# A change to a kernel

A Trainium2 kernel in raw Bass. Each change is traced through the code before it is run; then its result is given, and at the end why.

## The inputs

From the reference program:

~~~python
kernel_name = 'mk_adj_preln_d2_adj_128_8f1b4a'
~~~

The reference program's inputs, by name, type and shape:

~~~text
x: float32 [16, 1024, 128]
adj: float32 [1024, 1024]
L0_gnn_weight: float32 [128, 128]
L0_gnn_bias: float32 [128]
L1_gnn_w3_w: float32 [128, 256]
L1_gnn_w3_b: float32 [128]
L1_gnn_u3_w: float32 [128, 128]
L1_gnn_u3_b: float32 [128]
L1_gnn_w4_w: float32 [128, 256]
L1_gnn_w4_b: float32 [128]
L1_gnn_w5_w: float32 [128, 256]
L1_gnn_w5_b: float32 [128]
L1_gnn_u5_w: float32 [128, 128]
L1_gnn_u5_b: float32 [128]
~~~

## The kernel

This version passes the check below. Parts that the changes do not touch are left out, as marked.

~~~python
import concourse.bass as bass
from concourse import mybir
from contextlib import ExitStack
def gnn_kernel(nc, x, adj, w0, b0, w3, b3, u3, c3, w4, b4, w5, b5, u5, c5, out):
    F32 = mybir.dt.float32
    F16 = mybir.dt.float16
    I32 = mybir.dt.int32
    ACT = mybir.ActivationFunctionType
    ALU = mybir.AluOpType
    BATCHES, NODES, D = x.shape
    P = 128
    BLOCKS = NODES // P
    HALF = NODES // 2
    HB = BLOCKS // 2
    GROUPS = BATCHES // 4
    STEPS = 5
    END = STEPS - 1
# ... lines 18 to 21 left out
    STEP_ORDER = (K_A0, K_S1, K_S2, K_A1, K_S3, K_B1, K_S4)
# ... lines 23 to 27 left out
    PLACE = {K_A0: 0, K_A1: 1, K_B1: 3, K_S2: 4, K_S4: 5, K_S3: 6, K_S1: 7}
    QUARTERS = (0, 3, 2, 1)
    POS = {0: 0, 3: 1, 2: 2, 1: 3}
    SIDES = (slice(0, 4, 3), slice(1, 3))
# ... lines 32 to 37 left out
    NEWTON_STEPS = 3
    MOMENT_OPS = 6 + 4 * NEWTON_STEPS
# ... lines 40 to 45 left out
    with ctx:
# ... lines 47 to 52 left out
        def sem(name):
            return ctx.enter_context(nc.semaphore(name))
# ... lines 55 to 98 left out
        END_PARTS = ((slice(0, 2), slice(2, 4)), (slice(0, 8, 4), slice(2, 8, 5)))
        xr = [sb(f"xr{k}", [P, 2 * BLOCKS, D])[:, :, :] for k in range(3)]
        xr.append(area[:, 3, :, :].rearrange("p q n -> p (q n)").rearrange("p (b d) -> p b d", d=D))
        ysc = sb("ysc", [P, 2 * BLOCKS, D])
# ... lines 103 to 116 left out
        rstd = two("rstd", [P, 2 * BLOCKS])
        var_eps = two("var_eps", [P, 2 * BLOCKS])
        newton = two("newton", [P, 2 * BLOCKS])
        shift = two("shift", [P, 2 * BLOCKS])
# ... lines 121 to 126 left out
        END_BANK = {0: ps_u[0], 3: ps_u[1], 2: ps_u[2], 1: ps_a}
# ... lines 128 to 156 left out
        turned_hi = [sem(f"turned_hi{k}") for k in range(KS)]
        turned_lo = [sem(f"turned_lo{k}") for k in range(KS)]
        end_hi_in = [sem(f"end_hi_in{k}") for k in range(2)]
        end_lo_in = [sem(f"end_lo_in{k}") for k in range(2)]
        first_in = [[sem(f"first_in{s}{k}") for k in range(2)] for s in range(2)]
        prod_done = sem("prod_done")
        r_done = sem("r_done")
        z_done = sem("z_done")
        v_done = sem("v_done")
        l0_done = sem("l0_done")
        end_done = sem("end_done")
        minus_done = sem("minus_done")
        last_hi_in = [sem(f"last_hi_in{q}") for q in range(4)]
        last_lo_in = [sem(f"last_lo_in{q}") for q in range(4)]
        last_part_done = sem("last_part_done")
        kept_done = sem("kept_done")
        moved_done = sem("moved_done")
        last_h_done = sem("last_h_done")
        evac_done = sem("evac_done")
        m_hi_done = sem("m_hi_done")
        h16_hi_done = sem("h16_hi_done")
        s16_hi_done = sem("s16_hi_done")
        r_ready = sem("r_ready")
        z_ready = sem("z_ready")
        rh_hi_done = sem("rh_hi_done")
# ... lines 182 to 187 stand in the diff
        s_done = sem("s_done")
        s16_lo_done = sem("s16_lo_done")
        rh_done = sem("rh_done")
        rh_lo_done = sem("rh_lo_done")
        diff_done = sem("diff_done")
        zdiff_done = sem("zdiff_done")
        h_ready = sem("h_ready")
        x1_ready = sem("x1_ready")
        out_lo_ready = sem("out_lo_ready")
        out_ready = sem("out_ready")
        stats_done = [sem(f"stats_done{layer}") for layer in range(2)]
        n_sum_done = [sem(f"n_sum_done{layer}") for layer in range(2)]
        n_lo_done = [sem(f"n_lo_done{layer}") for layer in range(2)]
        h_first_done = sem("h_first_done")
        x_biased = [sem(f"x_biased{k}") for k in range(2)]
        moment_asked = sem("moment_asked")
        moment_op = [sem(f"moment_op{layer}") for layer in range(2)]
        def quarter(t, q):
            return t[:, HB * q:HB * (q + 1), :]
        def flat(t):
            return t.rearrange("p b d -> p (b d)")
        def rows(t, b0_, k0):
            return t[:, b0_:b0_ + HB, :].rearrange("p b (q k) -> p b q k", k=BLOCKS)[:, :, :, k0:k0 + HB]
        A11, A12 = rows(adj_in, 0, 0), rows(adj_in, 0, HB)
        A21, A22 = rows(adj_in, HB, 0), rows(adj_in, HB, HB)
# ... lines 213 to 243 left out
        def n_layer(p, slot):
            return 2 * p + slot
# ... lines 246 to 265 left out
        def moments(e, p, layer, slot):
            n, op = n_layer(p, slot), moment_op[layer]
            c = MOMENT_OPS * n
            st, v, t, r, g = stats[slot], var_eps[slot], newton[slot], rstd[slot], gap[slot]
# ... lines 270 to 273 left out
            e.tensor_tensor(mean[slot][:, :], st[:, :, 1], st[:, :, 4], op=ALU.add)
            e.tensor_tensor(g[:, :], st[:, :, 1], st[:, :, 4], op=ALU.subtract)
            e.tensor_tensor(v[:, :], st[:, :, 2], st[:, :, 5], op=ALU.add).then_inc(op, 1)
# ... lines 277 to 279 left out
            e.tensor_scalar(v[:, :], v[:, :], 1.0 / D, EPS, ALU.mult, ALU.add).then_inc(op, 1)
# ... lines 281 to 283 left out
            e.tensor_tensor(v[:, :], v[:, :], g[:, :], op=ALU.add).then_inc(op, 1)
            wait_apart(4)
            e.tensor_scalar(r[:, :].bitcast(I32), v[:, :].bitcast(I32), -0.5, RSQRT_GUESS, ALU.mult, ALU.add)
            e.tensor_scalar(g[:, :], v[:, :], 0.5, None, ALU.mult).then_inc(op, 1)
            for k in range(NEWTON_STEPS):
# ... lines 289 to 294 left out
                e.tensor_scalar(t[:, :], t[:, :], -last_by, 1.5 * last_by, ALU.mult, ALU.add).then_inc(op, 1)
                e.wait_ge(op, c + 4 * k + 8)
                e.tensor_tensor(r[:, :], r[:, :], t[:, :], op=ALU.mult).then_inc(op, 1)
            e.wait_ge(op, c + MOMENT_OPS - 1)
            e.tensor_tensor(shift[slot][:, :], mean[slot][:, :], r[:, :], op=ALU.mult).then_inc(op, 1)
        def opening_moments(dve, slot):
            n, op = n_layer(0, slot), moment_op[1]
            c = MOMENT_OPS * n
            st, v, t, r, m = stats[slot], var_eps[slot], newton[slot], rstd[slot], mean[slot]
            dve.wait_ge(stats_done[1], n + 1)
            dve.tensor_tensor(t[:, :], st[:, :, 1], st[:, :, 4], op=ALU.subtract)
            dve.tensor_tensor(v[:, :], st[:, :, 2], st[:, :, 5], op=ALU.add)
            dve.tensor_tensor(m[:, :], st[:, :, 1], st[:, :, 4], op=ALU.add).then_inc(op, 1)
            dve.wait_ge(op, c + 1)
            dve.tensor_scalar(v[:, :], v[:, :], 1.0 / D, EPS, ALU.mult, ALU.add)
# ... lines 310 to 312 left out
            dve.tensor_tensor(v[:, :], v[:, :], t[:, :], op=ALU.add).then_inc(op, 1)
            dve.wait_ge(op, c + 3)
            dve.tensor_scalar(r[:, :].bitcast(I32), v[:, :].bitcast(I32), -0.5, RSQRT_GUESS, ALU.mult, ALU.add
                              ).then_inc(op, 1)
            for k in range(NEWTON_STEPS):
# ... lines 318 to 324 left out
                dve.scalar_tensor_tensor(out=r[:, :], in0=t[:, :], scalar=1.5 * last_by, in1=r[:, :], op0=ALU.add,
                                         op1=ALU.mult).then_inc(op, 1)
            dve.wait_ge(op, c + OPENING_OPS - 1)
            dve.scalar_tensor_tensor(out=shift[slot][:, :], in0=m[:, :], scalar=-0.5, in1=r[:, :], op0=ALU.mult,
                                     op1=ALU.mult).then_inc(op, MOMENT_OPS - OPENING_OPS + 1)
        def n_place_free(e, p, layer, slot, part):
            ks = ((K_A0, K_A1), (K_B1,), (K_S1, K_S2), (K_S3, K_S4))[part]
            if layer == 0 and slot == 1 and p > 0:
                e.wait_ge(prod_done, max(made(g_layer(p, 0), k, LAYER_ORDER) for k in ks))
            elif layer == 0 and p > 1:
                e.wait_ge(prod_done, KS * (g_step(p - 1, 0, 0) + 1))
                e.wait_ge(out_ready, 4 * (p - 1))
            elif layer == 0 and p > 0:
# ... lines 338 to 340 left out
            elif layer == 1 and slot == 0 and p > 0:
                e.wait_ge(prod_done, max(made(g_layer(p, 1), k, LAYER_ORDER) for k in ks))
            elif layer == 1 and slot == 1 and p > 0:
                e.wait_ge(prod_done, max(made(g_step(p - 1, END, 1), k) for k in ks))
            elif layer == 1 and slot == 1:
# ... lines 346 to 348 left out
        def _(sp):
            def batches(p, slot):
                return slice(4 * p + 2 * slot, 4 * p + 2 * slot + 2)
            def load_x(p, slot):
                n = n_layer(p, slot)
# ... lines 354 to 357 left out
                sp.dma_start(xr[n % 4].rearrange("p (n b) d -> p n (b d)", n=2),
                             x_dram[:, batches(p, slot), :]).then_inc(x_loaded[n % 4], 16)
            def store(p, slot):
                n = n_layer(p, slot)
                sp.wait_ge(out_ready, 2 * n + 2)
                sp.dma_start(out_dram[:, batches(p, slot), :],
                             xr[n % 4].rearrange("p (n b) d -> p n (b d)", n=2)
# ... lines 365 to 405 left out
            def turn_first(p, slot):
                n = n_layer(p, slot)
# ... lines 408 to 411 left out
                for q in range(4):
                    for done, source, dest in ((n_hi_done[1], ny_hi if in_ny(p, slot) else nx_hi, h16_hi[slot]),
                                               (n_lo_done[1], ny_lo if in_ny(p, slot) else nx_lo, h16_lo[slot])):
# ... lines 415 to 421 left out
            def layer(p, slot):
                if p == 0 and slot == 1:
                    turn_first(0, 0)
                elif slot == 1:
                    turn_end(p - 1, 0)
            def step(p, t, slot):
# ... lines 428 to 444 left out
                elif t == END:
                    turn(p, t - 1, 1, g)
                elif slot == 1:
                    turn(p, t, 0, g)
                elif t > 0:
                    turn(p, t - 1, 1, g)
            all_rounds(layer, step)
            n = n_layer(GROUPS - 1, 0)
            for k, batch in enumerate((1, 0)):
                sp.wait_ge(out_ready, 2 * n + 1 + k)
                sp.dma_start(out_dram[:, BATCHES - 4 + batch, :], xr[n % 4][:, BLOCKS * batch:BLOCKS * (batch + 1), :
                                                                            ].rearrange("p b d -> p (b d)")
                             ).then_inc(stored[n % 4], 16)
            n = n_layer(GROUPS - 1, 1)
            for q in QUARTERS:
                sp.wait_ge(out_ready, 2 * n + 1 + POS[q])
                sp.dma_start(out_dram[:, BATCHES - 2 + q // 2, (q % 2) * HB * D:(q % 2 + 1) * HB * D],
                             flat(quarter(xr[n % 4], q))).then_inc(stored[n % 4], 16)
# ... lines 463 to 465 left out
        def _(pool):
# ... lines 467 to 471 left out
            def scale_weights():
# ... lines 473 to 475 left out
                nc.gpsimd.tensor_scalar(w_max[:, 0:3], w_max[:, 0:3], m_inv[:, :], 1.0, ALU.mult, ALU.mult
                                        ).then_inc(w_op, 1)
                pool.wait_ge(w_op, 1)
                nc.gpsimd.tensor_scalar(w_max[:, 1:2], w_max[:, 1:2], w_max[:, 0:1], None, ALU.max)
                nc.gpsimd.tensor_scalar(w_max[:, 2:3], w_max[:, 2:3], w_max[:, 4:5], None, ALU.max
                                        ).then_inc(w_op, 1)
                pool.wait_ge(w_op, 2)
                nc.gpsimd.tensor_scalar(w_max[:, 1:2], w_max[:, 1:2], w_max[:, 3:4], None, ALU.max).then_inc(w_op, 1)
                pool.wait_ge(w_op, 3)
                nc.gpsimd.tensor_scalar(w_exp[:, :], w_max[:, 1:3].bitcast(I32), 1.0 / EXP_UNIT, LEAST_EXP,
                                        ALU.mult, ALU.max).then_inc(w_op, 1)
                pool.wait_ge(w_op, 4)
                nc.gpsimd.tensor_scalar(w_scale[:, :].bitcast(I32), w_exp[:, :], -EXP_UNIT,
                                        (254 + TOP_EXP) * EXP_UNIT, ALU.mult, ALU.add)
                nc.gpsimd.tensor_scalar(w_inv[:, :].bitcast(I32), w_exp[:, :], EXP_UNIT, -TOP_EXP * EXP_UNIT,
                                        ALU.mult, ALU.add).then_inc(w_op, 1)
                pool.wait_ge(w_op, 5)
                for w, by, also in ((WZR, GATES, m_inv[:, :]), (WR, GATES, m_inv[:, :]), (WV, CAND, m_inv[:, :]),
                                    (UZR, GATES, 1.0 / SCALE16), (UV, CAND, 1.0 / SCALE16)):
                    last = nc.gpsimd.tensor_scalar(w_raw[:, w, :], w_raw[:, w, :], w_scale[:, by:by + 1], also,
                                                   ALU.mult, ALU.mult)
                last.then_inc(w_scaled, 1)
            def bias_x(p, slot):
                n = n_layer(p, slot)
                pool.wait_ge(b0_in, 16)
# ... lines 501 to 511 stand in the diff
                for slot in range(2):
                    moments(pool, p, 0, slot)
                for slot in range(2):
                    bias_x(p, slot)
                for slot in range(2):
                    moments(pool, p, 1, slot)
        @block.tensor
        def _(pe):
            pe.wait_ge(ident_done, 2)
            def transpose_rows(k, js=range(HB)):
                for j in js:
                    unit = HB * T_RANK[k] + j
                    if k in T_SUMMED:
                        pe.wait_ge(t_sum_done, T_SUMMED[k])
                    else:
                        pe.wait_ge(adj_in_done[j + (HB if k in (K_Y12, K_S4) else 0)], 16)
                    if unit >= len(ps_adj):
                        pe.wait_ge(t_hi_done, unit - len(ps_adj) + 1)
                        pe.wait_ge(t_lo_done, unit - len(ps_adj) + 1)
                    for i in range(HB):
                        last = nc.tensor.transpose(ps_adj[unit % len(ps_adj)][:, i * P:(i + 1) * P],
                                                   T_ROWS[k][:, j, :, i], ident[:, :])
                    last.then_inc(adjT_done, 1)
            def transpose_weights():
                pe.wait_ge(w_scaled, 1)
                pe.wait_ge(t_lo_done, HB * (T_RANK[K_S1] + 1))
                pe.wait_ge(m_lo_done, 3)
                for k in range(1, 6):
                    last = nc.tensor.transpose((ps_v[1], ps_c)[k // 5][:, (k - 1) % 4 * D:((k - 1) % 4 + 1) * D],
                                               w_raw[:, k, :], ident[:, :])
                last.then_inc(wT_done, 1)
            def block_product(k, a_hi, a_lo, js=range(HB)):
                opens, o = k in OPENS, P_BANK[k]
                for j in js:
                    for n, (a, b) in enumerate(((a_hi, t_hi), (a_hi, t_lo), (a_lo, t_hi))):
                        last = nc.tensor.matmul(o[:, :], a[:, PLACE[k], j, :], b[:, k, j, :],
                                                start=(opens and j == 0 and n == 0), stop=(j == HB - 1 and n == 2),
                                                skip_group_check=not opens)
                if js[-1] == HB - 1:
                    last.then_inc(prod_done, 1)
            def bank_free(g, k):
                if g == 2 and k in (K_A0, K_A1):
                    pe.wait_ge(m_lo_done, 4 * g - (1 if k == K_A0 else 0))
                elif k == K_A0 and g > 0:
                    pe.wait_ge(m_lo_done, 4 * (g - 1) + 1 + POS[2])
                elif k == K_S1 and g > 0:
                    pe.wait_ge(c_done, 3 * g)
                elif k == K_S2:
                    pe.wait_ge(evac_done, 3 * g + 1)
                elif k == K_S3:
                    pe.wait_ge(evac_done, 3 * g + 2)
                elif k == K_B1:
                    pe.wait_ge(evac_done, 3 * g + 3)
                elif k == K_S4:
                    pe.wait_ge(c_done, 3 * g + 2)
            def direct_product(g, q):
# ... lines 568 to 570 left out
                elif g == 1:
                    pe.wait_ge(m_lo_done, DIRECT_RANK[q] + 2)
                batch = q // 2
                for half, k in enumerate(DIRECT[DIRECT_RANK[q]][1:]):
# ... lines 575 to 577 left out
                    pe.wait_ge(n_lo_done[0], 4 * g + 2 * batch + 2)
                    for j in range(HB):
                        for n, (a, b) in enumerate(((ny_hi, 0), (ny_hi, 1), (ny_lo, 0))):
                            last = nc.tensor.matmul(o[:, :], a[:, 4 * g + q - q % 2 + half, j, :],
                                                    t_block(b, k)[:, j, :], start=(half == 0 and j == 0 and n == 0),
                                                    stop=(half == 1 and j == HB - 1 and n == 2))
                last.then_inc(prod_done, KS - 3 if DIRECT_RANK[q] == 3 else 1)
            def split_count(n, k):
                return 4 * n + {K_A0: 1, K_A1: 1, K_B1: 2, K_S1: 3, K_S2: 3, K_S3: 4, K_S4: 4}[k]
            def layer_product(p, slot, k, js=range(HB)):
                n = n_layer(p, slot)
                if js[0] == 0:
                    bank_free(g_layer(p, slot), k)
                    pe.wait_ge(n_hi_done[0], split_count(n, k))
                    pe.wait_ge(n_lo_done[0], split_count(n, k))
# ... lines 593 to 601 left out
            def step_product(p, t, slot, k):
# ... lines 603 to 606 left out
                if t == 0:
                    n = n_layer(p, slot)
                    pe.wait_ge(n_hi_done[1], split_count(n, k))
                    pe.wait_ge(n_lo_done[1], split_count(n, k))
# ... lines 611 to 641 left out
            def layer_out(p, slot, q):
                g, n = g_layer(p, slot), n_layer(p, slot)
                pe.wait_ge(m_hi_done, 4 * g + (DIRECT_RANK if p == 0 else POS)[q] + 1)
                pe.wait_ge(m_lo_done, 4 * g + (DIRECT_RANK if p == 0 else POS)[q] + 1)
                for k in range(HB):
# ... lines 647 to 650 left out
                    last = nc.tensor.matmul(out_block, m_lo[:, q, c], w_hi[:, L0, :], start=False, stop=True)
                last.then_inc(l0_done, 1)
            def layer(p, slot):
# ... lines 654 to 670 left out
                elif p == 0:
# ... lines 672 to 694 left out
            def step(p, t, slot):
                g, s, before = g_step(p, t, slot), n_step(p, t, slot), layer_before(p, t, slot)
                step_product(p, t, slot, K_A0)
                if before is None:
                    v_product(s - 1, 2)
                    v_product(s - 1, 1)
                else:
# ... lines 702 to 704 left out
                    for q in QUARTERS[3:] if p == 0 and t == 0 else QUARTERS:
                        layer_out(*before, q)
# ... lines 707 to 720 left out
                if before is not None:
                    pe.wait_ge(x1_ready, 4 * n_layer(*before) + 4)
# ... lines 723 to 753 left out
            def turn_moved(q):
                pe.wait_ge(moved_done, POS[q] + 1)
                for k in range(HB):
                    c = slice(k * P, (k + 1) * P)
                    last = nc.tensor.matmul(END_BANK[q][:, c], cand[:, q, c], ident[:, :], start=False,
                                            stop=True, skip_group_check=True)
                last.then_inc(end_done, 1)
            def turn_state(q):
                pe.wait_ge(last_h_done, POS[q] + 1)
                for k in range(HB):
                    c = slice(k * P, (k + 1) * P)
                    last = nc.tensor.transpose(END_BANK[q][:, c], cand[:, q, c], ident[:, :])
                last.then_inc(end_done, 1)
# ... lines 767 to 773 left out
        def _(act):
# ... lines 775 to 790 left out
                                         ps_adj[unit % len(ps_adj)][:, :].rearrange("p (i q) -> p i q", q=P),
                                         ACT.Identity, scale=top_scale[:, 0:1]).then_inc(t_hi_done, 1)
            def round_weights():
                act.wait_ge(w0_in, 16)
                nc.scalar.activation(w_hi[:, L0, :], w_raw[:, L0, :], ACT.Identity, scale=top_scale[:, 1:2]
                                     ).then_inc(w_hi_done, 1)
            def round_turned_weights():
                act.wait_ge(wT_done, 1)
                nc.scalar.activation(w_hi[:, 1:5, :].rearrange("p k d -> p (k d)"), ps_v[1][:, :], ACT.Copy)
                nc.scalar.activation(w_hi[:, 5, :], ps_c[:, 0:D], ACT.Copy).then_inc(w_hi_done, 1)
            def ysc_free(p, layer, slot):
                if layer == 0 and slot == 0 and p > 0:
                    act.wait_ge(n_lo_done[1], 4 * n_layer(p - 1, 1) + 4)
                elif layer == 0 and slot == 1:
                    act.wait_ge(n_lo_done[0], 4 * n_layer(p, 0) + 4)
                elif layer == 1 and slot == 0:
                    act.wait_ge(n_lo_done[0], 4 * n_layer(p, 1) + 4)
                elif layer == 1 and slot == 1:
                    act.wait_ge(n_lo_done[1], 4 * n_layer(p, 0) + 4)
            def normalise(p, layer, slot, quarters=range(4)):
                n = n_layer(p, slot)
                act.wait_ge(moment_op[layer], MOMENT_OPS * (n + 1))
                if quarters[0] == 0:
                    ysc_free(p, layer, slot)
                source = xr[n % 4]
                for q in quarters:
# ... lines 817 to 823 stand in the diff
                dest8 = dest[:, :, :, :].rearrange("p k b d -> p k (b d)")
                if part < 2:
# ... lines 826 to 831 stand in the diff
                if layer == 0 and p == 0:
                    at = (slice(2 * part, 2 * part + 2), slice(4 * slot + 2 * part, 4 * slot + 2 * part + 2))
                nc.scalar.activation(dest8[:, at[1], :], rows4[:, at[0], :], ACT.Copy
                                     ).then_inc(n_hi_done[layer], 2 if layer == 0 and p == 0 else 1)
            def round_h(s, slot, side):
                act.wait_ge(h_ready, 2 * s + side + 1)
                nc.scalar.activation(h16_hi[slot][:, SIDES[side], :], h[slot][:, SIDES[side], :], ACT.Copy
                                     ).then_inc(h16_hi_done, 1)
            def round_s(p, t, slot, part):
                e = n_sum(p, t, slot)
                act.wait_ge(s_done, 4 * e + 2 * part + 2)
                for k in ((K_S1, K_S2), (K_S3, K_S4))[part]:
                    if e > 0:
                        act.wait_ge(turned_hi[k], 16 * e)
                if p > 0 and t == 0 and slot == 0:
                    act.wait_ge(out_ready, 4 * p - 2)
                nc.scalar.activation(s16_hi[:, 2 * part:2 * part + 2, :], state_sum[:, 2 * part:2 * part + 2, :],
                                     ACT.Copy).then_inc(s16_hi_done, 1)
            def evacuate(g, s, n, order=STEP_ORDER):
                k, q = ((K_A0, 0), (K_S2, 1), (K_S3, 3))[n]
                act.wait_ge(prod_done, made(g, k, order))
                if s > 0:
                    act.wait_ge(h_ready, 2 * (s - 1) + 1 + POS[q] // 2)
                if g > 2:
                    act.wait_ge(m_lo_done, 4 * (g - 1) + POS[q] + 1)
                nc.scalar.activation(m_sum[:, q, :], ps_a[:, :], ACT.Copy).then_inc(evac_done, 1)
            def round_m(g, q, order=STEP_ORDER):
                if g < 2:
                    if g == 1:
                        act.wait_ge(l0_done, POS[q] + 1)
                    act.wait_ge(prod_done, made_direct(g, q))
                    source = direct_bank(g, q)[:, :]
                elif q == 2:
                    act.wait_ge(prod_done, made(g, K_B1, order))
                    source = ps_a[:, :]
                else:
                    act.wait_ge(c_done, 3 * g + {0: 1, 3: 2, 1: 3}[q])
                    source = m_sum[:, q, :]
                nc.scalar.activation(m_hi[:, q, :], source, ACT.Copy, scale=M_SCALE).then_inc(m_hi_done, 1)
# ... lines 871 to 888 left out
            def layer(p, slot):
                g = g_layer(p, slot)
                if p == 0 and slot == 0:
                    normalise(0, 0, 0)
                    act.wait_ge(top_ready, 1)
                    round_rows(K_A0)
                    round_n(0, 0, 0, 0)
                    round_rows(K_A1)
                    round_n(0, 0, 0, 1)
                    round_rows(K_Y12)
                    round_rows(K_S4)
                    round_weights()
                    round_m(g, 0)
                    normalise(0, 0, 1, range(2))
                    round_m(g, 2)
                    round_n(0, 0, 1, 0)
                    round_rows(K_S1)
                    normalise(0, 0, 1, range(2, 4))
                    round_m(g, 3)
                    round_n(0, 0, 1, 1)
                    round_m(g, 1)
                    round_rows(K_S2)
                    round_turned_weights()
                    act.wait_ge(bias_done, 1)
                elif p == 0:
                    round_m(g, 0)
                    round_m(g, 2)
                    round_rows(K_S3)
# ... lines 917 to 923 stand in the diff
                    round_n(0, 1, 0, 2)
                else:
                    t, other = (END, 0) if slot == 1 else (END - 1, 1)
                    s = n_step(p - 1, t, other)
                    candidate(s, 3)
                    if slot == 1:
                        round_n(p, 0, 1, 3)
                    candidate(s, 2)
                    candidate(s, 1)
                    evacuate(g, s + 1, 0, LAYER_ORDER)
                    round_h(s, other, 0)
                    evacuate(g, s + 1, 1, LAYER_ORDER)
                    round_h(s, other, 1)
                    if slot == 0:
                        normalise(p, 0, 1, range(1))
                    evacuate(g, s + 1, 2, LAYER_ORDER)
                    round_m(g, 0, LAYER_ORDER)
                    round_m(g, 3, LAYER_ORDER)
                    if slot == 0:
                        normalise(p, 0, 1, range(1, 2))
                    round_m(g, 2, LAYER_ORDER)
                    if slot == 1:
                        normalise(p, 1, 0, range(2))
                    if slot == 0:
                        round_s(p - 1, t, other, 0)
                    round_m(g, 1, LAYER_ORDER)
                    if slot == 0:
                        round_s(p - 1, t, other, 1)
            def step(p, t, slot):
                g, s, before = g_step(p, t, slot), n_step(p, t, slot), layer_before(p, t, slot)
                first0, first1 = t == 0 and slot == 0, t == 0 and slot == 1
                if before is None:
# ... lines 956 to 959 left out
                    if steps_ahead(p, t, slot, 2, 1):
                        normalise(p + 1, 0, 0, range(1))
                    if steps_ahead(p, t, slot, 3, 0):
                        normalise(p + 1, 0, 0, range(2, 3))
                    if first0:
                        normalise(p, 1, 1, range(2))
                    if first1:
                        round_n(p, 1, 1, 3)
# ... lines 968 to 971 left out
                    if steps_ahead(p, t, slot, 2, 1):
                        normalise(p + 1, 0, 0, range(1, 2))
                    if steps_ahead(p, t, slot, 3, 0):
                        normalise(p + 1, 0, 0, range(3, 4))
                    if first0:
                        normalise(p, 1, 1, range(2, 3))
                    round_h(s - 1, 1 - slot, 1)
                    evacuate(g, s, 1)
                    if sums:
                        round_s(before_p, before_t, 1 - slot, 0)
                        round_s(before_p, before_t, 1 - slot, 1)
                    if first0:
                        round_n(p, 1, 1, 0)
                        normalise(p, 1, 1, range(3, 4))
                        round_n(p, 1, 1, 1)
                else:
                    if t == 0:
                        round_n(p, 1, 0, 3)
                    if t == END and slot == 0:
                        normalise(p + 1, 0, 1, range(2, 4))
                    if t == END and slot == 1:
                        round_n(p + 1, 1, 0, 0)
                        normalise(p + 1, 1, 0, range(2, 4))
                    evacuate(g, s, 0, order_of(p, t, slot))
                    if t == END and slot == 0:
                        round_n(p + 1, 0, 1, 0)
# ... lines 998 to 1022 stand in the diff
                sigmoid_z(s, 0)
                sigmoid_r(s, 2)
                if steps_ahead(p, t, slot, END, 1):
                    round_n(p + 1, 1, 0, 2)
                sigmoid_z(s, 3)
                sigmoid_r(s, 1)
                round_rh(s, 2)
                candidate(s, 0)
                round_rh(s, 1)
                if steps_ahead(p, t, slot, 3, 1):
                    round_n(p + 1, 0, 0, 2)
                if steps_ahead(p, t, slot, END, 0):
                    round_n(p + 1, 0, 1, 2)
                if first0:
                    round_n(p, 1, 1, 2)
                if steps_ahead(p, t, slot, END, 1):
                    round_n(p + 1, 1, 0, 3)
                sigmoid_z(s, 2)
                sigmoid_z(s, 1)
                if steps_ahead(p, t, slot, 3, 1):
                    round_n(p + 1, 0, 0, 3)
            act.sem_inc(evac_done, 6)
            all_rounds(layer, step)
            s = n_step(GROUPS - 1, END, 1)
            for q in (3, 2, 1):
                candidate(s, q)
        @block.vector
        def _(dve):
            def block_top(b):
                dve.wait_ge(adj_in_done[b], 16)
                last = nc.vector.tensor_reduce(block_max[:, b:b + 1], adj_in[:, b, :], axis=mybir.AxisListType.X,
                                               op=ALU.max, apply_absolute_value=True)
                if b == BLOCKS - 1:
                    last.then_inc(top_op, 1)
            def top_factors():
# ... lines 1058 to 1075 left out
                nc.vector.tensor_scalar(top_inv[:, :].bitcast(I32), top_exp[:, :], EXP_UNIT, -TOP_EXP * EXP_UNIT,
                                        ALU.mult, ALU.add).then_inc(top_op, 1)
                nc.vector.tensor_scalar(top_scale[:, :].bitcast(I32), top_exp[:, :], -EXP_UNIT,
                                        (254 + TOP_EXP) * EXP_UNIT, ALU.mult, ALU.add)
# ... lines 1080 to 1083 left out
            def sum_rows(k):
# ... lines 1085 to 1087 left out
                elif k == K_S2:
                    dve.wait_ge(t_sum_done, 1)
                    nc.vector.tensor_sub(t2_rows, A22, A11).then_inc(t_sum_done, 1)
                elif k == K_S3:
# ... lines 1092 to 1130 left out
            def statistics0(p, slot):
                n = n_layer(p, slot)
                source = xr[n % 4]
                dve.wait_ge(x_loaded[n % 4], 16 * (n // 4 + 1))
                for b in range(2 * BLOCKS):
                    last = nc.vector.bn_stats(stats[slot][:, b, :], source[:, b, :])
                last.then_inc(stats_done[0], 1)
            def layer_sum(p, slot):
                n = n_layer(p, slot)
                x1 = xr[n % 4]
                dve.wait_ge(x_biased[slot], 16 * (p + 1))
                def quarter_stats(q):
                    dve.wait_ge(x1_ready, 4 * n + POS[q] + 1)
                    for b in range(HB * q, HB * (q + 1)):
                        last = nc.vector.bn_stats(stats[slot][:, b, :], x1[:, b, :])
                    if POS[q] == 3:
                        last.then_inc(stats_done[1], 1)
                for k, q in enumerate(QUARTERS):
                    dve.wait_ge(l0_done, 4 * n + POS[q] + 1)
                    nc.vector.scalar_tensor_tensor(out=flat(quarter(x1, q)), in0=L_BANK[q][:, :], scalar=l0_inv[:, :],
                                                   in1=flat(quarter(x1, q)), op0=ALU.mult, op1=ALU.add
# ... lines 1152 to 1155 left out
            def rest_n(p, layer, slot, part):
                n, hi, lo = n_layer(p, slot), *((nx_hi, nx_lo) if layer == 1 and not in_ny(p, slot) else (ny_hi, ny_lo))
                rows4 = ysc[:, :, :].rearrange("p (q b) d -> p q (b d)", q=4)
                hi8 = hi[:, :, :, :].rearrange("p k b d -> p k (b d)")
                lo8 = lo[:, :, :, :].rearrange("p k b d -> p k (b d)")
                dve.wait_ge(n_hi_done[layer], 4 * n + (2 * part + 2 if layer == 0 and p == 0 else part + 1))
                n_place_free(dve, p, layer, slot, part)
                at = ((slice(0, 2), slice(0, 2)), (slice(3, 4), slice(3, 4)) if layer == 0 else
                      (slice(2, 4), slice(2, 4)), (slice(0, 4, 3), slice(4, 8, 3)), (slice(1, 3), slice(5, 7)))[part]
                if layer == 0 and p == 0:
                    at = (slice(2 * part, 2 * part + 2), slice(4 * slot + 2 * part, 4 * slot + 2 * part + 2))
                nc.vector.tensor_sub(lo8[:, at[1], :], rows4[:, at[0], :], hi8[:, at[1], :]
                                     ).then_inc(n_lo_done[layer], 2 if layer == 0 and p == 0 else 1)
            def sum_n(p, layer, slot, parts=range(2)):
                n, done = n_layer(p, slot), n_sum_done[layer]
                a0, a1, b0_, b1 = (flat(quarter(ysc, q)) for q in range(4))
                if 0 in parts:
                    dve.wait_ge(n_lo_done[layer], 4 * n + 2)
                    if layer == 0:
                        dve.wait_ge(y_ready[0], 4 * n + 4)
# ... lines 1176 to 1182 left out
            def first_h(p, slot, parts=range(2)):
                for k in parts:
                    part = (slice(None), slice(2 * k, 2 * k + 2), slice(None))
                    dve.wait_ge(first_in[slot][k], 4 * 16 * (p + 1))
                    nc.vector.tensor_add(h[slot][part], h16_hi[slot][part], h16_lo[slot][part]
                                         ).then_inc(h_first_done, 1)
# ... lines 1189 to 1193 left out
            def rest_m(g, q):
                dve.wait_ge(m_hi_done, 4 * g + (DIRECT_RANK if g < 2 else POS)[q] + 1)
                source = ps_a[:, :] if q == 2 else m_sum[:, q, :]
                if g < 2:
                    source = direct_bank(g, q)[:, :]
                nc.vector.scalar_tensor_tensor(out=m_lo[:, q, :], in0=source, scalar=M_SCALE, in1=m_hi[:, q, :],
                                               op0=ALU.mult, op1=ALU.subtract).then_inc(m_lo_done, 1)
            def new_state(s, slot, side):
                part = (slice(None), SIDES[side], slice(None))
                dve.wait_ge(cand_ready, 4 * s + 2 * side + 2)
                nc.vector.scalar_tensor_tensor(out=cand[part], in0=cand[part], scalar=SCALE16, in1=h[slot][part],
# ... lines 1205 to 1207 left out
                nc.vector.tensor_mul(cand[part], cand[part], z[part]).then_inc(zdiff_done, 1)
                dve.wait_ge(zdiff_done, 2 * s + side + 1)
                nc.vector.tensor_add(h[slot][part], h[slot][part], cand[part]).then_inc(h_ready, 1)
            def rest_h16(s, slot, side):
                part = (slice(None), SIDES[side], slice(None))
                dve.wait_ge(h16_hi_done, 2 * s + side + 1)
                nc.vector.tensor_sub(h16_lo[slot][part], h[slot][part], h16_hi[slot][part]).then_inc(h16_lo_done, 1)
            def sum_state(e, s, slot, k):
# ... lines 1216 to 1220 left out
                elif k == 1:
                    dve.wait_ge(s_done, 4 * e + 1)
                    nc.vector.tensor_sub(s2, s1, a0).then_inc(s_done, 1)
                elif k == 2:
# ... lines 1225 to 1228 left out
            def rest_s(e, part):
                two_of = (slice(None), slice(2 * part, 2 * part + 2), slice(None))
                dve.wait_ge(s16_hi_done, 2 * e + part + 1)
                for k in ((K_S1, K_S2), (K_S3, K_S4))[part]:
# ... lines 1233 to 1241 left out
            def output(p, slot, high, batch):
                n = n_layer(p, slot)
                x1 = xr[n % 4][:, BLOCKS * batch:BLOCKS * (batch + 1), :].rearrange("p (q b) d -> p q (b d)", q=2)
                part = (n16_hi if high else n16_lo)[slot][:, END_PARTS[slot][batch], :, :].rearrange("p q b d -> p q (b d)")
# ... lines 1246 to 1248 left out
                nc.vector.scalar_tensor_tensor(out=x1, in0=part, scalar=1.0 / SCALE16, in1=x1, op0=ALU.mult,
                                               op1=ALU.add).then_inc(out_ready if high else out_lo_ready, 1)
            def last_output(q, high, second):
                n = n_layer(GROUPS - 1, 0)
                x1 = quarter(xr[n % 4], q)
# ... lines 1254 to 1256 left out
                op = nc.vector.scalar_tensor_tensor(
                    out=x1, in0=(n16_hi if high else n16_lo)[0][:, END_PLACE[0][q], :, :], scalar=1.0 / SCALE16,
                    in1=x1, op0=ALU.mult, op1=ALU.add)
                if not second:
                    op.then_inc(last_part_done, 1)
                elif q in (1, 2):
# ... lines 1263 to 1275 left out
            def layer(p, slot):
                g = g_layer(p, slot)
                if p == 0 and slot == 0:
# ... lines 1279 to 1283 left out
                    rest_n(0, 0, 0, 0)
                    rest_rows(K_A1)
                    rest_n(0, 0, 0, 1)
# ... lines 1287 to 1293 left out
                    rest_m(g, 0)
                    sum_rows(K_S2)
                    rest_m(g, 2)
                    sum_rows(K_S3)
                    rest_rows(K_S1)
                    rest_n(0, 0, 1, 0)
                    rest_m(g, 3)
                    rest_n(0, 0, 1, 1)
                    rest_m(g, 1)
# ... lines 1303 to 1305 left out
                elif p == 0:
                    rest_m(g, 0)
                    layer_sum(0, 0)
                    opening_moments(dve, 0)
                    rest_m(g, 2)
                    rest_rows(K_S3)
                    rest_n(0, 1, 0, 0)
                    rest_m(g, 3)
                    rest_rows(K_B1)
                    rest_n(0, 1, 0, 1)
                    rest_m(g, 1)
                    sum_n(0, 1, 0)
                    rest_n(0, 1, 0, 2)
                else:
                    t, other = (END, 0) if slot == 1 else (END - 1, 1)
                    s, e = n_step(p - 1, t, other), n_sum(p - 1, t, other)
                    if slot == 1:
                        rest_n(p, 0, 1, 2)
                    new_state(s, other, 0)
                    new_state(s, other, 1)
                    if slot == 1:
                        rest_n(p, 0, 1, 3)
# ... lines 1328 to 1331 left out
                    rest_m(g, 0)
                    rest_m(g, 3)
                    if slot == 0:
                        sum_state(e, s, other, 0)
                    rest_m(g, 2)
# ... lines 1337 to 1342 left out
                    rest_m(g, 1)
                    if slot == 0:
                        rest_s(e, 0)
            def step(p, t, slot):
                g, s, before = g_step(p, t, slot), n_step(p, t, slot), layer_before(p, t, slot)
                other, first0, first1 = 1 - slot, t == 0 and slot == 0, t == 0 and slot == 1
                if before is None:
# ... lines 1350 to 1355 left out
                    if first1:
                        rest_n(p, 1, 1, 3)
                    if sums:
                        sum_state(e, s - 1, other, 0)
                    rest_h16(s - 1, other, 0)
                    if sums:
                        for k in range(1, 4):
                            sum_state(e, s - 1, other, k)
                    rest_h16(s - 1, other, 1)
                else:
                    sums = False
                    if t == 0:
                        rest_n(p, 1, 0, 3)
                    if t == END and slot == 0:
                        rest_s(n_sum(p, END - 1, 1), 1)
                    if t == END and slot == 1:
                        rest_n(p + 1, 1, 0, 0)
                        for high in (False, True):
                            for batch in range(2):
                                output(p, 0, high, batch)
                        rest_n(p + 1, 1, 0, 1)
                    layer_sum(*before)
                    if t == 0:
                        opening_moments(dve, 1)
                    if t == END and slot == 0:
                        rest_n(p + 1, 0, 1, 0)
# ... lines 1382 to 1389 stand in the diff
                last = t == END and slot == 1 and final(p)
                if last:
                    last_output(0, True, False)
                    last_output(0, False, True)
                    last_output(3, True, False)
                    last_output(3, False, True)
                if steps_ahead(p, t, slot, END, 1):
# ... lines 1397 to 1404 stand in the diff
                    last_output(2, True, False)
# ... lines 1406 to 1426 stand in the diff
                rest_m(g, 1)
                if first0:
                    sum_n(p, 1, 1, [0])
                if last:
                    last_output(1, True, False)
                if steps_ahead(p, t, slot, END, 0):
                    sum_n(p + 1, 0, 1, [1])
                if steps_ahead(p, t, slot, 3, 0):
                    rest_n(p + 1, 0, 0, 0)
                if steps_ahead(p, t, slot, 3, 1):
                    sum_n(p + 1, 0, 0, [1])
                times_h(s, slot, 2)
                if last:
                    last_output(1, False, True)
                    keep(s, 0)
                if first0:
                    sum_n(p, 1, 1, [1])
                if steps_ahead(p, t, slot, END, 1):
                    rest_n(p + 1, 1, 0, 2)
                times_h(s, slot, 1)
                rest_rh(s, 2)
                if last:
                    keep(s, 3)
                rest_rh(s, 1)
                if last:
                    keep(s, 2)
                if first0:
                    rest_n(p, 1, 1, 2)
                    first_h(p, 1)
                if steps_ahead(p, t, slot, END, 1):
                    rest_n(p + 1, 1, 0, 3)
# ... lines 1458 to 1461 left out
                if steps_ahead(p, t, slot, 3, 0):
                    rest_n(p + 1, 0, 0, 1)
                    sum_n(p + 1, 0, 0, [0])
                if steps_ahead(p, t, slot, 3, 1):
                    rest_n(p + 1, 0, 0, 2)
                    rest_n(p + 1, 0, 0, 3)
# ... lines 1468 to 1473 left out
            s, n = n_step(GROUPS - 1, END, 1), n_layer(GROUPS - 1, 1)
# ... lines 1475 to 1481 left out
            for q in QUARTERS:
                dve.wait_ge(end_done, POS[q] + 1)
                x1 = flat(quarter(xr[n % 4], q))
                nc.vector.scalar_tensor_tensor(out=x1, in0=END_BANK[q][:, :], scalar=1.0 / SCALE16, in1=x1,
                                               op0=ALU.mult, op1=ALU.add).then_inc(out_ready, 1)
# ... lines 1487 to 1504 left out
~~~

## The check

Each version is built for the chip and then run in the instruction-level simulator with its race detector on. The run must end, and the outputs must be finite and agree with the reference within bounds. A version can fail by a data race, a semaphore race, a deadlock, NaN or inf, wrong values, a read of memory that it has not written, or a refusal by the build. The simulator fills memory that was never written with NaN and refuses most reads of bytes that still belong to an earlier tile.

## Change 1, to the kernel above

~~~diff
--- before.py
+++ after.py
@@ -182,6 +182,8 @@
         cand_ready = sem("cand_ready")
         y_ready = [sem(f"y_ready{layer}") for layer in range(2)]
         n_hi_done = [sem(f"n_hi_done{layer}") for layer in range(2)]
+        y_late_done = sem("y_late_done")
+        y_late_op = sem("y_late_op")
         c_done = sem("c_done")
         m_lo_done = sem("m_lo_done")
         h16_lo_done = sem("h16_lo_done")
@@ -501,11 +503,24 @@
                 pool.wait_ge(y_ready[0], 4 * n + 4)
                 pool.dma_start(xr[n % 4], b0_rows[:, :].unsqueeze(1).to_broadcast([P, 2 * BLOCKS, D]),
                                accum_op=ALU.add).then_inc(x_biased[slot], 16)
+            def normalise_late(slot):
+                n = n_layer(0, slot)
+                pool.wait_ge(moment_op[1], MOMENT_OPS * (n + 1))
+                pool.wait_ge(n_lo_done[slot], 8 - 4 * slot)
+                for b in range(2 * HB, 4 * HB):
+                    last = nc.gpsimd.tensor_scalar(ysc[:, b, :], xr[n][:, b, :], rstd[slot][:, b:b + 1],
+                                                   shift[slot][:, b:b + 1], ALU.mult, ALU.add)
+                last.then_inc(y_late_op, 1)
+                pool.wait_ge(y_late_op, slot + 1)
+                nc.gpsimd.tensor_scalar(ysc[:, 2 * HB:4 * HB, :], ysc[:, 2 * HB:4 * HB, :], 0.0, None, ALU.max
+                                        ).then_inc(y_late_done, 1)
             moments(pool, 0, 0, 0)
             bias_x(0, 0)
             moments(pool, 0, 0, 1)
             scale_weights()
             bias_x(0, 1)
+            for slot in range(2):
+                normalise_late(slot)
             pool.wait_ge(top_spread, 1)
             nc.gpsimd.tensor_scalar(minus_ident, ident[:, :], -1.0, None, ALU.mult).then_inc(minus_done, 1)
             for p in range(1, GROUPS):
@@ -817,7 +832,7 @@
                     for b in range(HB * q, HB * (q + 1)):
                         last = nc.scalar.activation(ysc[:, b, :], source[:, b, :], ACT.Relu,
                                                     bias=shift[slot][:, b:b + 1], scale=rstd[slot][:, b:b + 1])
-                    last.then_inc(y_ready[layer], 1)
+                    last.then_inc(y_ready[layer], 3 if p == 0 and layer == 1 and q == 1 else 1)
             def round_n(p, layer, slot, part):
                 n, dest = n_layer(p, slot), nx_hi if layer == 1 and not in_ny(p, slot) else ny_hi
                 rows4 = ysc[:, :, :].rearrange("p (q b) d -> p q (b d)", q=4)
@@ -826,6 +841,8 @@
                     act.wait_ge(y_ready[layer], 4 * n + 2 * part + 2)
                 else:
                     act.wait_ge(n_sum_done[layer], 4 * n + part + 1)
+                if p == 0 and layer == 1 and part == 1:
+                    act.wait_ge(y_late_done, slot + 1)
                 n_place_free(act, p, layer, slot, part)
                 at = ((slice(0, 2), slice(0, 2)), (slice(3, 4), slice(3, 4)) if layer == 0 else
                       (slice(2, 4), slice(2, 4)), (slice(0, 4, 3), slice(4, 8, 3)), (slice(1, 3), slice(5, 7)))[part]
@@ -917,7 +934,6 @@
                     normalise(0, 1, 0, range(2))
                     round_n(0, 1, 0, 0)
                     round_m(g, 3)
-                    normalise(0, 1, 0, range(2, 4))
                     round_rows(K_B1)
                     round_n(0, 1, 0, 1)
                     round_m(g, 1)
@@ -998,25 +1014,26 @@
                         round_n(p + 1, 0, 1, 1)
                     if t == END and slot == 1:
                         round_n(p + 1, 1, 0, 1)
-                    if t == 0:
-                        normalise(0, 1, 1, range(2))
                     evacuate(g, s, 1, order_of(p, t, slot))
                     if t == 0:
-                        normalise(0, 1, 1, range(2, 3))
+                        round_m(g, 0)
                 evacuate(g, s, 2, order_of(p, t, slot))
-                if before is not None and t == 0:
-                    normalise(0, 1, 1, range(3, 4))
-                    round_n(0, 1, 1, 0)
-                round_m(g, 0)
+                if p > 0 or not first0:
+                    round_m(g, 0)
                 round_m(g, 3)
                 if first0 and p == 0:
-                    round_n(p, 1, 1, 1)
+                    normalise(0, 1, 1, range(2))
                 if steps_ahead(p, t, slot, 3, 0):
                     round_n(p + 1, 0, 0, 0)
                     round_n(p + 1, 0, 0, 1)
-                round_m(g, 2)
+                if p > 0 or not first0:
+                    round_m(g, 2)
                 sigmoid_r(s, 0)
                 sigmoid_r(s, 3)
+                if first0 and p == 0:
+                    round_n(0, 1, 1, 0)
+                    round_m(g, 2)
+                    round_n(0, 1, 1, 1)
                 round_rh(s, 0)
                 round_rh(s, 3)
                 round_m(g, 1)
@@ -1382,8 +1399,6 @@
                         rest_n(p + 1, 0, 1, 1)
                 if first0 and p > 0:
                     rest_n(p, 1, 1, 0)
-                elif first0:
-                    first_h(0, 0)
                 sum_m(g, 0, order_of(p, t, slot))
                 if first0 and p > 0:
                     first_h(p, 0, range(1))
@@ -1397,8 +1412,11 @@
                     sum_n(p + 1, 1, 0, [0])
                 if sums:
                     rest_s(e, 0)
-                rest_m(g, 0)
+                if p > 0 or not first0:
+                    rest_m(g, 0)
                 sum_m(g, 3, order_of(p, t, slot))
+                if first0 and p == 0:
+                    rest_m(g, 0)
                 if first0 and p > 0:
                     first_h(p, 0, range(1, 2))
                 if last:
@@ -1406,21 +1424,26 @@
                 if sums:
                     rest_s(e, 1)
                 rest_m(g, 3)
+                if first0 and p == 0:
+                    first_h(0, 0)
                 if last:
                     last_output(2, False, True)
                 if steps_ahead(p, t, slot, END, 0):
                     sum_n(p + 1, 0, 1, [0])
                 if steps_ahead(p, t, slot, END, 1):
                     sum_n(p + 1, 1, 0, [1])
-                if first0 and p == 0:
-                    rest_n(0, 1, 1, 0)
-                if first0:
+                if first0 and p > 0:
                     rest_n(p, 1, 1, 1)
-                rest_m(g, 2)
+                if p > 0 or not first0:
+                    rest_m(g, 2)
                 if t == 0:
                     dve.wait_ge(h_first_done, 2 * n_layer(p, slot) + 2)
                 times_h(s, slot, 0)
                 times_h(s, slot, 3)
+                if first0 and p == 0:
+                    rest_n(0, 1, 1, 0)
+                    rest_m(g, 2)
+                    rest_n(0, 1, 1, 1)
                 rest_rh(s, 0)
                 sum_m(g, 1, order_of(p, t, slot))
                 rest_rh(s, 3)
~~~

### Trace

1. The hunks, in order.
- Two semaphores, `y_late_done` and `y_late_op`, are added.
- GpSimd gains `normalise_late(slot)`: it reads `xr[n]`, `rstd`, `shift` and writes quarters 2 and 3 of `ysc`. It is called for slots 0 and 1 after `bias_x(0, 1)`, before `minus_ident`.
- In `normalise`, `y_ready[1]` rises by 3 at p=0, q=1.
- `round_n` at p=0, layer 1, part 1 waits on `y_late_done`.
- ScalarE's `layer(0,1)` loses `normalise(0, 1, 0, range(2, 4))`.
- ScalarE's step(0,0,0) is reordered: `round_m(g, 0)` before the third evacuation, `normalise` of quarters 0 and 1 after `round_m(g, 3)`, and `round_n` parts 0 and 1 around `round_m(g, 2)` after two `sigmoid_r`.
- VectorE's step(0,0,0): `first_h(0, 0)` goes after `rest_m(g, 3)`, `rest_m(g, 0)` after `sum_m(g, 3)`, and `rest_n` parts 0 and 1 around `rest_m(g, 2)` after two `times_h`.

2. `y_ready[1]` counts. For slot 0, q=0 gives 1 and q=1 gives 4. For slot 1 they give 5 and 8. `round_n` part 0 waits for `4 * n + 2`, so 2 and 6; each is reached only by the q=1 increment. Part 1 waits for 4 and 8, and in addition `y_late_done` 1 and 2. The total per slot stays 4, so later groups keep their thresholds. ScalarE is strict FIFO and is the only writer of this semaphore in the printed code. Counts agree.

3. Is `ysc` free when GpSimd writes? Slot 0 waits `n_lo_done[0] >= 8`. At p=0, layer 0, each `rest_n` adds 2, with two parts per slot: 4 after slot 0, 8 after slot 1. `ysc_free` asks `4 * n_layer(0, 1) + 4` = 8, the same. Slot 1 waits `n_lo_done[1] >= 4`, which is `rest_n(0, 1, 0, 3)`, again `ysc_free`'s value. Each `rest_n` follows the matching `n_hi_done`, so ScalarE's reads are also over. `sum_n(0, 1, 0)` precedes `rest_n` part 2 on VectorE. ScalarE writes quarters 0 and 1 at the same time, which are different bytes. No overlap.

4. Are the inputs ready? `moment_op[1] >= MOMENT_OPS * (n + 1)` is met at the end of `opening_moments`, whose last increment is on the `shift` write. That chain starts from `stats_done[1]`, after `x1_ready` for all quarters, so `xr[n]` is final. The sign is -0.5 * m * r with m twice the mean, hence shift = -mean * rstd. GpSimd computes x*rstd+shift and then max 0, the same function as `ACT.Relu` with that bias and scale.

5. Within GpSimd: 2*HB tensor_scalars, an increment on the last, `wait_ge(y_late_op, slot + 1)`, then an in-place max. The Trainium skill's GPSIMD page says that consecutive Pool instructions are no barrier between cores. Here each core reads only its own partitions, and the wait stands between as well. Operands are SBUF with two [P,1] fp32 scalars of one dtype; no PSUM. Legal.

6. Who reads the late quarters? ScalarE's `round_n` part 1 reads `slice(2, 4)` after `y_late_done`. VectorE's `rest_n` part 1 follows `n_hi_done[1]`; `sum_n` waits `n_lo_done[1] >= 4 * n + 2`, so both parts. Does part 0 touch a late quarter? It reads `slice(0, 2)` only. Closed.

7. Later overwrites. `rstd` and `shift` are next written by `moments(pool, 1, ...)` on GpSimd itself, after the wait on `y_late_op` proved the reads complete. ScalarE's reads of quarters 0 and 1 end at the +3 increment; lines 270 to 273, where `moments` may wait, are left out, but the value 4n+4 still implies those reads are done. `xr[0]` and `xr[1]` are next changed by `output`, after `rest_n` calls that stand behind `y_late_done`.

8. Deadlock around slot 0. GpSimd needs `opening_moments(dve, 0)`, which needs `layer_sum(0, 0)`, `x_biased[0]` and `l0_done`. `bias_x(0, 0)` and `bias_x(0, 1)` both precede the late work. ScalarE reaches `round_n(0, 1, 0, 1)` after `round_m(g, 3)` and `round_rows(K_B1)`. VectorE's own wait for it is in `rest_n(0, 1, 0, 1)`, after `opening_moments(dve, 0)`. No cycle.

9. Slot 1. GpSimd needs `n_lo_done[1] >= 4` and `opening_moments(dve, 1)`. Both come at the head of VectorE's step(0,0,0), before `sum_m(g, 0)`. `round_n(0, 1, 0, 3)` is first in ScalarE's step. `layer_sum(0, 1)` needs `x_biased[1]`, issued before `normalise_late`. No cycle.

10. The early `round_m(g, 0)`, g=2, waits `c_done >= 7`, from `sum_m(g, 0)`. Can `sum_m(g, 0)` need the third evacuation, now behind it? Its body is left out. The printed pattern has `bank_free` holding K_S3 on evacuation 2 and K_B1 on evacuation 3, while q=0 uses evacuation 1 (K_A0) and is summed first. Nothing printed requires evacuation 3. VectorE then runs `sum_m(g, 3)`, whose evacuation follows `round_m(g, 0)` on ScalarE; that needs only `sum_m(g, 0)`, already issued. Consistent.

11. Could TensorE need `rest_m(g, 0)` before K_S3? In the passing order the third evacuation, which waits K_S3, preceded `round_m(g, 0)`, so K_S3 cannot depend on m quarter 0. Overwriting `m_hi` quarter 0 while `layer_out(0, 1, 0)` reads it? `sum_m(g, 0)` follows `layer_sum(0, 1)`, which waited `l0_done` for all four quarters. Closed.

12. The moved tail. ScalarE: `sigmoid_r` 0 and 3, `round_n` 0, `round_m` 2, `round_n` 1, `round_rh` 0. VectorE: `rest_m` 0, `rest_m` 3, `first_h`, `times_h` 0 and 3, `rest_n` 0, `rest_m` 2, `rest_n` 1, `rest_rh` 0. The sequences pair in the same order. `times_h` waits `h_first_done >= 2`, given by the two increments of `first_h(0, 0)` just before. The `m_hi_done` order 0, 3, 2, 1 is kept. `sigmoid_r(s, 3)` would hang if TensorE put a wait for m quarter 2 ahead of the second r product; most of lines 707 to 753 is left out, and the order 0, 3, 2, 1 speaks against it.

13. Duplicates or omissions. At p=0 first0 each of `round_m` 0, 2 and `rest_m` 0, 2 runs once; `rest_n(0, 1, 1, 0)` and `(…, 1)` once; other steps keep theirs through `p > 0 or not first0`. The branch `if t == 0` under a non-None `before` formerly hard-coded (0, 1, 1), so it is step(0,0,0) only.

14. `minus_ident` is now written after step(0,0,0) is under way. Its readers wait on `minus_done` in left-out lines; the semaphore is declared among those of the final phase. An early TensorE wait would hang, but none is printed.

15. Weighing: the riskiest new access is GpSimd's write of `ysc` quarters 2 and 3 for slot 1, closed by `pool.wait_ge(n_lo_done[slot], 8 - 4 * slot)`, with `act.wait_ge(y_late_done, slot + 1)` on the reading side. What remains is a hang through unseen TensorE order or an early `minus_done` wait. The forecast is a pass.

Verdict before the run: it passes the check (chance of passing: 80 in 100).

### Result

The version passed the check. It also gave the right result on a Trainium2 chip.

## Why change 1 passed

A near version deadlocked:

~~~text
DeadlockException: Deadlock detected!
simulate(): machine quiescent with 23 timeline(s) still parked — deadlock:
  core 0 I-11704: parked on SemWait { wait: SyncWait { sync_type: semaphore, id: 190, ant_name: Some("y_late_done"), wait_mode: sem_ge_imm, wait_value: Some(1), wait_reg: None }, receive_overhead_ns: 8 }
  core 0 I-15066: parked on SemWait { wait: SyncWait { sync_type: semaphore, id: 189, ant_name: Some("n_hi_done1"), wait_mode: sem_ge_imm, wait_value: Some(2), wait_reg: None }, receive_overhead_ns: 7 }
[cut]
~~~

From that version to this one:

~~~diff
--- before.py
+++ after.py
@@ -507,5 +507,5 @@
                 n = n_layer(0, slot)
                 pool.wait_ge(moment_op[1], MOMENT_OPS * (n + 1))
-                pool.wait_ge(n_lo_done[1 - slot], 4)
+                pool.wait_ge(n_lo_done[slot], 8 - 4 * slot)
                 for b in range(2 * HB, 4 * HB):
                     last = nc.gpsimd.tensor_scalar(ysc[:, b, :], xr[n][:, b, :], rstd[slot][:, b:b + 1],
~~~

The riskiest new line is GpSimd's gate before it overwrites quarters 2 and 3 of `ysc`: `pool.wait_ge(n_lo_done[slot], 8 - 4 * slot)`. Slot 0 waits for `n_lo_done[0]` = 8: four `rest_n` calls of layer 0 at p = 0, each adding 2. VectorE issues all four before `layer_sum(0, 0)`, so none needs the late result. Slot 1 waits for `n_lo_done[1]` = 4, slot 0's four parts of layer 1. Both equal the values in `ysc_free`.

The near version had `n_lo_done[1 - slot]` and 4. Slot 0 then waited for `n_lo_done[1]` = 4, but that count comes from splitting slot 0's own layer-1 data. `rest_n(0, 1, 0, 0)` brings it to 1. `rest_n(0, 1, 0, 1)` waits for `n_hi_done[1]` = 2, which `round_n(0, 1, 0, 1)` raises only after `act.wait_ge(y_late_done, slot + 1)`, that is 1. GpSimd raises that after its gate, so the cycle is closed.

The two parked waits printed fit: `y_late_done` at 1, likely ScalarE's `round_n`, and `n_hi_done1` at 2, likely VectorE's `rest_n`. GpSimd's own parked wait lies in the cut part, if listed. The deciding rule comes from the code: the gate must count the previous user of the buffer, and never work that needs the gated write.

The trace in hindsight. The forecast was right. Step 3 decided it by recounting 4 and 8 against `ysc_free`, and steps 8 and 9 followed both slots through GpSimd, ScalarE and VectorE without finding a cycle. 

Steps 10, 12 and 14 rested partly on left-out lines: the body of `sum_m`, TensorE's order in its step, and the readers of `minus_done`. The passing run settles that none of these hangs. Step 7 left out whatever `moments` waits on in its unprinted lines; the run reported no race there. The chip result was also correct.

To carry over. When part of a buffer's refill moves to another engine, check that its reuse wait counts the previous user's last read. Then walk that count's producers back to see that none waits on the refill itself.
